# A change to a kernel

A Trainium2 kernel in raw Bass. Each change is traced through the code before it is run; then its result is given, and at the end why.

## The inputs

From the reference program:

~~~python
kernel_name = 'mk_adaln_attn_ffn_d2_seqx_r4_dc7b98'
~~~

The reference program's inputs, by name, type and shape:

~~~text
x: float32 [2, 1024, 256]
condB_tauraws: float32 [2]
cond_256: float32 [2, 64]
condB_bn2: float32 [2]
cond_1024: float32 [2, 256]
itok_B_0_2: int32 [2]
condB_zX: float32 [2]
condB_zY: float32 [2]
condB_zR: float32 [2]
itok_B_0_7: int32 [2]
L0_cond_tau_ctx: float32 []
L0_cond_Wg: float32 [256, 512]
L0_cond_bg: float32 [256]
L0_cond_Wn1: float32 [64, 256]
L0_cond_bn1: float32 [64]
L0_cond_Wsoma: float32 [256, 256]
L0_cond_bsoma: float32 [256]
L0_cond_Wtemp: float32 [256, 256]
L0_cond_btemp: float32 [256]
L0_cond_Wout: float32 [256, 256]
L0_cond_gamma: float32 [256]
L0_cond_beta: float32 [256]
L0_attn_ln1_w: float32 [256]
L0_attn_ln1_b: float32 [256]
L0_attn_in_proj_w: float32 [1160, 256]
L0_attn_conv_w: float32 [640, 4]
L0_attn_conv_b: float32 [640]
L0_attn_dt_bias: float32 [8]
L0_attn_A_log: float32 [8]
L0_attn_D: float32 [8]
L0_attn_norm_w: float32 [512]
L0_attn_out_proj_w: float32 [256, 512]
L0_attn_ln2_w: float32 [256]
L0_attn_ln2_b: float32 [256]
L0_attn_mlp_w1: float32 [1024, 256]
L0_attn_mlp_b1: float32 [1024]
L0_attn_mlp_w2: float32 [256, 1024]
L0_attn_mlp_b2: float32 [256]
L0_cond2_W1: float32 [256, 64]
L0_cond2_b1: float32 [64]
L0_cond2_v: float32 [64]
L0_ffn_keys: float32 [16, 256]
L0_ffn_w1: float32 [16, 1024, 256]
L0_ffn_b1: float32 [16, 1024]
L0_ffn_w2: float32 [16, 256, 1024]
L0_ffn_b2: float32 [16, 256]
L0_ffn_rw: float32 [16, 256]
L0_ffn_rb: float32 [16]
L1_attn_Wq: float32 [256, 256]
L1_attn_Wk: float32 [256, 256]
L1_attn_Wv: float32 [256, 256]
L1_attn_Wo: float32 [256, 256]
L1_attn_lambda_q1: float32 [32]
L1_attn_lambda_k1: float32 [32]
L1_attn_lambda_q2: float32 [32]
L1_attn_lambda_k2: float32 [32]
L1_attn_gamma: float32 [64]
L1_cond2_weight: float32 [8, 256, 256]
L1_cond2_bias: float32 [8, 256]
L1_ffn_wg: float32 [256, 8]
L1_ffn_w1: float32 [8, 256, 1024]
L1_ffn_b1: float32 [8, 1024]
L1_ffn_w2: float32 [8, 1024, 256]
L1_ffn_b2: float32 [8, 256]
~~~

## The kernel

This version passes the check below. Parts that the changes do not touch are left out, as marked.

~~~python
from contextlib import ExitStack
import numpy as np
import concourse.bass as bass
from concourse import mybir
F32 = mybir.dt.float32
I32 = mybir.dt.int32
U32 = mybir.dt.uint32
BF16 = mybir.dt.bfloat16
F32R = mybir.dt.float32r
ALU = mybir.AluOpType
ACT = mybir.ActivationFunctionType
AX = mybir.AxisListType
STAGE = "y"
B, T, E = 2, 1024, 256
N = B * T
P = 128
NT = N // P
TB = T // P
# ... lines 19 to 21 left out
HID = 64
# ... lines 23 to 25 left out
FB = FF // P
# ... lines 27 to 37 left out
CONSTS = [("ident", 128), ("le", 128), ("gt", 128), ("lt", 128), ("ones", 128), ("lap", 512), ("penp", 128),
          ("pens", 128), ("penc", 128), ("delta8", 64), ("penb", 24), ("iota", 16), ("cntp", 8), ("causal", 128)]
# ... lines 40 to 48 left out
def shape_constants():
# ... lines 50 to 55 left out
    put("ident", (r == q) * 1.0)
# ... lines 57 to 69 left out
    put("delta8", np.broadcast_to(np.eye(8), (P, 8, 8)))
# ... lines 71 to 77 left out
def cond_phase(nc, k):
    ps, c = k.ps, k.col
    with ExitStack() as ctx:
        def sb(name, shape, dt=F32):
            return ctx.enter_context(nc.sbuf_tensor(name, shape, dt))
# ... lines 83 to 101 left out
        def _(sp):
# ... lines 103 to 107 left out
            sp.dma_start(k.rows[:, :], k.d["rows"].partition_broadcast(P)).then_inc(k.s_rows, 16)
# ... lines 109 to 113 left out
            sp.dma_start(k.X[:, :, 0:E], k.d["x"].rearrange("(i p) e -> p i e", p=P)).then_inc(k.s_x, 16)
# ... lines 115 to 172 left out
        def _(act):
            act.wait_ge(k.s_rows, 16)
            nc.scalar.activation(tmp[:, 0:3], k.rows[:, 0:3], ACT.Exp).then_inc(k.c_tau, 1)
            act.wait_ge(k.c_bdiff, 2)
            nc.scalar.activation(bw[:, :, :], bw[:, :, :], ACT.Exp).then_inc(k.c_bexp, 1)
            act.wait_ge(k.s_small, 32)
            def evac(g, out, func, bias, m=P):
                act.wait_ge(k.c_mm, g + 1)
                nc.scalar.activation(out, ps[0:m, g % 8, :], func, bias=bias).then_inc(k.c_evac, 1)
# ... lines 182 to 195 left out
            for r in range(2):
                act.wait_ge(k.c_var, r + 1)
                nc.scalar.activation(rstd[:, :], mv[:, :, 1], ACT.Sqrt, bias=k.eps[:, 0:1]).then_inc(k.c_sd, 1)
        @block.vector
        def _(dve):
            then = chain(k, dve, "dve")
            nc.vector.memset(k.eps[:, :], EPS).then_inc(k.c_init, 1)
            nc.vector.memset(k.X[:, :, E:E + 1], 1.0).then_inc(k.c_init, 1)
# ... lines 204 to 206 left out
            then(nc.vector.reciprocal(alpha[:, :], tmp[:, 3:6]))
# ... lines 208 to 213 left out
            for d in range(2):
                nc.vector.tensor_scalar(w2b[:, d, :], k.const("ones")[0:HID], c("wn2", d)[0:HID], None,
# ... lines 216 to 218 left out
            for b in range(B):
                tok = slice(b * T, (b + 1) * T)
                for f in range(EB):
                    nc.vector.tensor_tensor_scan(ctxT[:, f, tok], alpha[:, 2:3].to_broadcast([P, T]), xT[:, f, tok],
# ... lines 223 to 225 left out
            then(nc.vector.reciprocal(tmp[:, 2:4], tmp[:, 0:2]))
            for d in range(2):
                then(nc.vector.tensor_tensor(bw[:, :, d], bw[:, :, d], tmp[:, 2:4], ALU.mult))
            for b in range(B):
# ... lines 230 to 234 left out
                for f in (1, 0):
                    for d in range(2):
                        then(nc.vector.scalar_tensor_tensor(modT[:, d, f, tok], modT[:, d, 0, tok], 0.5,
                                                            gatT[:, f, tok], ALU.add, ALU.mult))
                        then(nc.vector.tensor_tensor_scan(modT[:, d, f, tok], alpha[:, d:d + 1].to_broadcast([P, T]),
# ... lines 240 to 257 left out
            then(nc.vector.reciprocal(rstd[:, :], rstd[:, :]))
# ... lines 259 to 270 left out
            then(nc.vector.reciprocal(rstd[:, :], rstd[:, :]))
# ... lines 272 to 275 left out
        def _(pool):
            pool.wait_ge(k.s_rows, 16)
            for q in range(4):
                r = k.res0[:, 4 * q:4 * q + 4, :]
                pool.wait_ge(k.c_norm, 4 * (q + 1))
                nc.gpsimd.tensor_tensor(r, r, k.row("gamma", 0, E).unsqueeze(1).to_broadcast([P, 4, E]),
                                        ALU.mult).then_inc(k.c_aff, 1)
                pool.wait_ge(k.c_aff, 2 * q + 1)
                nc.gpsimd.tensor_tensor(r, r, k.row("beta", 0, E).unsqueeze(1).to_broadcast([P, 4, E]),
# ... lines 285 to 287 left out
    def then(ins):
        count[0] += 1
        ins.then_inc(sem, 1)
        eng.wait_ge(sem, count[0])
    return then
def transpose_phase(nc, k, src, dst, wname, bname, s):
    with nc.Block() as block:
        @block.tensor
        def _(pe):
            for g in range(NW * EB):
                w, f = g // EB, g % EB
                for j in range(4):
                    last = nc.tensor.transpose(k.ps[:, g, j * P:(j + 1) * P], src[:, 4 * w + j, f * P:(f + 1) * P],
                                               k.const("ident"))
                last.then_inc(s["mm"], 1)
        def evacuate(eng, which):
            for g in range(which, NW * EB, 2):
# ... lines 305 to 309 left out
                elif bname is None:
                    if which:
                        nc.vector.tensor_scalar(out, k.ps[:, g, :], k.col(wname, f), None, ALU.mult)
                    else:
                        nc.scalar.activation(out, k.ps[:, g, :], ACT.Copy, scale=k.col(wname, f))
                elif which:
                    nc.vector.tensor_scalar(out, k.ps[:, g, :], k.col(wname, f), k.col(bname, f), ALU.mult, ALU.add)
                else:
                    nc.scalar.activation(out, k.ps[:, g, :], ACT.Identity, bias=k.col(bname, f),
# ... lines 319 to 325 left out
def inproj_phase(nc, k):
    ps = k.ps
    with ExitStack() as ctx:
        def sb(name, shape, dt=F32):
            return ctx.enter_context(nc.sbuf_tensor(name, shape, dt))
        pre = sb("pre", [P, 2, B, T + 3])
# ... lines 332 to 335 left out
        def _(pe):
# ... lines 337 to 352 left out
            nc.tensor.matmul(ps[:, DT, 0:P], k.const("le"), k.dtA[:, :], start=True, stop=True)
            nc.tensor.matmul(ps[0:DS, DT, P:2 * P], k.const("ones", 0, DS), k.dtA[:, :], start=False, stop=True,
                             skip_group_check=True).then_inc(k.i_cs, 1)
        @block.scalar
        def _(act):
            then = chain(k, act, "act")
            nc.scalar.activation(k.expA[:, :], k.row("alog", 0, NH), ACT.Exp).then_inc(k.i_expA, 1)
            act.wait_ge(k.i_abs, 1)
            then(nc.scalar.activation(z[:, 1, :], z[:, 1, :], ACT.Exp))
            nc.scalar.activation(z[:, 2, :], z[:, 1, :], ACT.Ln, bias=1.0).then_inc(k.i_ln, 1)
# ... lines 363 to 377 left out
            nc.scalar.activation(k.ecs[:, :], ps[:, DT, 0:P], ACT.Exp)
            nc.scalar.activation(k.etot[:, :], ps[0:DS, DT, P:2 * P], ACT.Exp)
        @block.vector
        def _(dve):
# ... lines 382 to 385 left out
            then(nc.vector.tensor_tensor(z[:, 0, :].rearrange(heads, h=NH), ps[:, DT, 0:P].rearrange(heads, h=NH),
                                         k.row("dtb", 0, NH).unsqueeze(1).to_broadcast([P, NT, NH]), ALU.add))
# ... lines 388 to 394 left out
            then(nc.vector.reciprocal(z[:, 3, :], z[:, 3, :]))
# ... lines 396 to 402 left out
            nc.vector.tensor_tensor(k.dtA[:, :].rearrange(heads, h=NH), z[:, 0, :].rearrange(heads, h=NH),
                                    k.expA[:, :].unsqueeze(1).to_broadcast([P, NT, NH]), ALU.mult).then_inc(k.i_dtA, 1)
            for cb in range(CB):
                dve.wait_ge(k.i_evac, NW * (cb + 1))
                out = k.post[:, cb, :].rearrange("p (b t) -> p b t", b=B)
# ... lines 408 to 420 left out
def ssd_phase(nc, k):
    ps = k.ps
    Z, XT, BC, SEG, YD, YO, S = 0, 1, 2, 3, 5, 6, 7
    with ExitStack() as ctx:
        def sb(name, shape, dt=F32):
            return ctx.enter_context(nc.sbuf_tensor(name, shape, dt))
# ... lines 427 to 444 left out
        def per_head(t, i, p=P, w=HD):
            return t[0:p, i * NH:(i + 1) * NH].unsqueeze(2).to_broadcast([p, NH, w])
        def off(i):
            return i - i // TB
        block = ctx.enter_context(nc.Block())
        @block.tensor
        def _(pe):
            def prepare(i):
# ... lines 453 to 455 left out
                for f in range(4):
                    last = nc.tensor.transpose(ps[:, XT, f * P:(f + 1) * P], k.post[:, f, tok], k.const("ident"))
# ... lines 458 to 460 left out
                nc.tensor.transpose(ps[:, BC, 0:DS], k.post[0:DS, 4, tok], k.const("ident", 0, DS)[0:DS, :])
# ... lines 462 to 466 left out
                for q in range(NH):
                    last = nc.tensor.matmul(ps[:, SEG + q // 4, (q % 4) * P:(q % 4 + 1) * P], G[:, q, :],
                                            k.const("le"), start=(q % 4 == 0), stop=True, skip_group_check=True)
# ... lines 470 to 476 left out
            def combine(i):
                c = i % TB
# ... lines 479 to 487 left out
                if c:
                    pe.wait_ge(k.m_h, i - i // TB)
# ... lines 490 to 493 left out
                if c < TB - 1:
                    pe.wait_ge(k.m_xdd, i + 1)
                    if i:
                        pe.wait_ge(k.m_h, i - i // TB)
# ... lines 498 to 505 left out
        def _(act):
# ... lines 507 to 510 left out
            for i in range(NT):
# ... lines 512 to 520 left out
                nc.scalar.activation(Ex[:, :, :], ps[:, SEG:SEG + 2, :].rearrange("p b (q t) -> p (b q) t", q=4),
                                     ACT.Exp).then_inc(k.m_E, 1)
# ... lines 523 to 530 left out
            nc.scalar.activation(k.rms[:, :], ss[:, :], ACT.Sqrt, bias=k.eps[:, 0:1], scale=1.0 / DI)
        @block.gpsimd
        def _(pool):
            for i in range(NT):
                if i:
                    pool.wait_ge(k.m_seg, i)
                nc.gpsimd.tensor_tensor(G[:, :, :], k.const("gt").unsqueeze(1).to_broadcast([P, NH, P]),
# ... lines 538 to 546 left out
                nc.gpsimd.tensor_tensor(heads(xD[:, i % 2, :]), heads(xst[:, i % 2, :]),
                                        k.row("dskip", 0, NH).unsqueeze(2).to_broadcast([P, NH, HD]),
                                        ALU.mult).then_inc(k.m_xD, 1)
        @block.vector
        def _(dve):
            then = chain(k, dve, "dve")
            def prepare(i):
                dve.wait_ge(k.m_bc, i + 1)
                if i >= 2:
                    dve.wait_ge(k.m_S, i - 1 - (i - 1) // TB)
# ... lines 557 to 559 left out
                nc.vector.tensor_tensor(cbm[:, :], ps[:, BC, P:2 * P], k.const("le"), ALU.mult).then_inc(k.m_bcu, 1)
# ... lines 561 to 564 left out
                nc.vector.tensor_tensor(M[:, i % 2, :, :], Ex[:, :, :],
                                        cbm[:, :].unsqueeze(1).to_broadcast([P, NH, P]), ALU.mult).then_inc(k.m_M, 1)
                dve.wait_ge(k.m_xdt, i + 1)
                nc.vector.tensor_tensor(heads(xdd[:, i % 2, :]), heads(xdt[:, i % 2, :]),
                                        Ex[:, :, P - 1:P].to_broadcast([P, NH, HD]), ALU.mult).then_inc(k.m_xdd, 1)
            def combine(i):
                c, yi = i % TB, y[:, i % 2, :]
# ... lines 572 to 581 left out
                if c == 0:
                    dve.wait_ge(k.m_S, i - i // TB + 1)
                    nc.vector.tensor_copy(h[:, :], ps[0:DS, S, :]).then_inc(k.m_h, 1)
                elif c < TB - 1:
                    then(nc.vector.tensor_tensor(heads(hd[:, :]), heads(h[:, :]), per_head(k.etot, i, p=DS),
                                                 ALU.mult))
                    dve.wait_ge(k.m_S, i - i // TB + 1)
# ... lines 589 to 598 left out
def outproj_phase(nc, k):
    ps = k.ps
    with ExitStack() as ctx:
        def sb(name, shape, dt=F32):
            return ctx.enter_context(nc.sbuf_tensor(name, shape, dt))
# ... lines 604 to 614 left out
        def _(pe):
            def turn(i):
                if i >= 4:
                    pe.wait_ge(k.o_evac, i - 3)
                for f in range(4):
                    last = nc.tensor.transpose(ps[:, TR + i % 4, f * P:(f + 1) * P], k.yg(i)[:, f * P:(f + 1) * P],
                                               k.const("ident"))
# ... lines 622 to 635 left out
        def _(act):
            for i in range(NT):
                act.wait_ge(k.o_tr, i + 1)
                if i >= 3:
                    act.wait_ge(k.o_mm, i - 2)
                nc.scalar.copy(ygT[:, i % 3, :, :], ps[:, TR + i % 4, :].rearrange("p (f t) -> p f t", f=4)
                               ).then_inc(k.o_evac, 1)
            act.wait_ge(k.o_var, 1)
            nc.scalar.activation(rstd[:, :], mv[:, :, 1], ACT.Sqrt, bias=k.eps[:, 0:1]).then_inc(k.o_sd, 1)
        @block.vector
        def _(dve):
            then = chain(k, dve, "dve")
            then(nc.vector.reciprocal(k.rms[:, :], k.rms[:, :]))
            for i in range(NT):
                dve.wait_ge(k.o_mm, i + 1)
                nc.vector.scalar_tensor_tensor(k.res0[:, i, :], ps[:, OUT + i % 4, 0:E], k.rms[:, i:i + 1],
                                               k.res0[:, i, :], ALU.mult, ALU.add).then_inc(k.o_x, 1)
                dve.wait_ge(k.o_x, i + 1)
                then(nc.vector.bn_stats(stats[:, i, :], k.res0[:, i, :]))
                last = nc.vector.bn_aggr(mv[:, i, :], stats[:, i, :])
            last.then_inc(k.o_var, 1)
            dve.wait_ge(k.o_sd, 1)
            then(nc.vector.reciprocal(rstd[:, :], rstd[:, :]))
            for i in range(NT):
                nc.vector.tensor_scalar(k.hn[:, i, :], k.res0[:, i, :], mv[:, i, 0:1], rstd[:, i:i + 1],
                                        ALU.subtract, ALU.mult)
        @block.gpsimd
        def _(pool):
            for q in range(4):
                pool.wait_ge(k.o_x, 4 * (q + 1))
                r, xs = k.res0[:, 4 * q:4 * q + 4, :], k.X[:, 4 * q:4 * q + 4, 0:E]
                nc.gpsimd.tensor_tensor(xs, xs, r, ALU.add).then_inc(k.o_add, 1)
                pool.wait_ge(k.o_add, q + 1)
                nc.gpsimd.tensor_tensor(xs, xs, k.row("mlpb2", 0, E).unsqueeze(1).to_broadcast([P, 4, E]), ALU.add)
def mlp_phase(nc, k):
    ps = k.ps
    with ExitStack() as ctx:
        hid = ctx.enter_context(nc.sbuf_tensor("hid", [P, 2, FB, W], F32))
        block = ctx.enter_context(nc.Block())
        @block.tensor
        def _(pe):
            def up(w):
                for f in range(FB):
                    g = w * FB + f
                    if g >= 4:
                        pe.wait_ge(k.p_act, g - 3)
                    for j in range(EB):
                        last = nc.tensor.matmul(ps[:, g % 4, :], k.mw1[:, j, f * P:(f + 1) * P],
                                                k.hT[:, j, w * W:(w + 1) * W], start=(j == 0), stop=(j == EB - 1))
                    last.then_inc(k.p_up, 1)
            def down(w):
                pe.wait_ge(k.p_act, (w + 1) * FB)
                for t in range(4):
                    i = 4 * w + t
                    if i >= 4:
                        pe.wait_ge(k.p_x, i - 3)
                    for f in range(FB):
                        last = nc.tensor.matmul(ps[:, 4 + t, 0:E], hid[:, w % 2, f, t * P:(t + 1) * P],
                                                k.mw2[:, f, :], start=(f == 0), stop=(f == FB - 1))
                    last.then_inc(k.p_down, 1)
            pe.wait_ge(k.s_mw, 32)
            up(0)
            for w in range(NW):
                if w + 1 < NW:
                    up(w + 1)
                down(w)
        @block.scalar
        def _(act):
            for w in range(NW):
                for f in range(FB):
                    act.wait_ge(k.p_up, w * FB + f + 1)
                    if w >= 2 and f == 0:
                        act.wait_ge(k.p_down, 4 * (w - 1))
                    nc.scalar.activation(hid[:, w % 2, f, :], ps[:, (w * FB + f) % 4, :], ACT.Gelu,
                                         bias=k.col("mlpb1", f)).then_inc(k.p_act, 1)
        @block.vector
        def _(dve):
            for i in range(NT):
                dve.wait_ge(k.p_down, i + 1)
                nc.vector.tensor_tensor(k.X[:, i, 0:E], k.X[:, i, 0:E], ps[:, 4 + i % 4, 0:E],
# ... lines 716 to 722 stand in the diff
        aT = sb("aT", [HID, N])
        vb = sb("vb", [HID, P])
        srow = sb("srow", [P, N])
        srev = sb("srev", [P, T])
        scol = sb("scol", [P, NT])
# ... lines 728 to 745 stand in the diff
        block = ctx.enter_context(nc.Block())
        @block.sync
        def _(sp):
            sp.dma_start(it[:, :], k.d["itok0"].partition_broadcast(P)).then_inc(k.s_it, 16)
        @block.tensor
        def _(pe):
            for w in range(NW):
                if w >= 2:
                    pe.wait_ge(k.q_tanh, w - 1)
                for j in range(EB):
                    last = nc.tensor.matmul(ps[0:HID, A + w % 2, :], k.c2w[:, j, :], k.hT[:, j, w * W:(w + 1) * W],
                                            start=(j == 0), stop=(j == EB - 1))
                last.then_inc(k.q_a, 1)
            pe.wait_ge(k.q_vb, 1)
            for w in range(NW):
                pe.wait_ge(k.q_tanh, w + 1)
                if w >= 2:
                    pe.wait_ge(k.q_srow, w - 1)
                nc.tensor.matmul(ps[:, ROW + w % 2, :], vb[:, :], aT[:, w * W:(w + 1) * W], start=True,
                                 stop=True).then_inc(k.q_row, 1)
            for i in range(NT):
                last = nc.tensor.matmul(ps[:, MISC, i:i + 1], aT[:, i * P:(i + 1) * P], k.col("c2v", 0)[0:HID],
                                        start=(i == 0), stop=True, skip_group_check=True)
            last.then_inc(k.q_col, 1)
            for b in range(B):
                pe.wait_ge(k.q_e8, b + 1)
# ... lines 772 to 788 stand in the diff
            then = chain(k, act, "act")
            for w in range(NW):
                act.wait_ge(k.q_a, w + 1)
                nc.scalar.activation(aT[:, w * W:(w + 1) * W], ps[0:HID, A + w % 2, :], ACT.Tanh,
                                     bias=k.col("c2b1", 0)[0:HID]).then_inc(k.q_tanh, 1)
            for w in range(NW):
                act.wait_ge(k.q_row, w + 1)
# ... lines 796 to 808 stand in the diff
            nc.vector.tensor_scalar(vb[:, :], k.const("ones")[0:HID], k.col("c2v", 0)[0:HID], None,
                                    ALU.mult).then_inc(k.q_vb, 1)
            dve.wait_ge(k.s_it, 16)
            then(nc.vector.tensor_copy(cnt[:, 0:B], it[:, :]))
            then(nc.vector.tensor_scalar(fl[:, 0, 0, :], cnt[:, 0:B], 0.0, None, ALU.is_equal))
            then(nc.vector.tensor_scalar(fl[:, 0, 1, :], cnt[:, 0:B], 1.0, None, ALU.is_equal))
            then(nc.vector.tensor_tensor(fl[:, 0, 2, :], fl[:, 0, 0, :], fl[:, 0, 1, :], ALU.add))
            then(nc.vector.tensor_scalar(fl[:, 0, 2, :], fl[:, 0, 2, :], -1.0, 1.0, ALU.mult, ALU.add))
            then(nc.vector.tensor_scalar(fl[:, 1, :, :], fl[:, 0, :, :], -1.0, None, ALU.mult))
            def blend(out, pieces, b, sign=0, p=P):
                f = lambda q: fl[0:p, sign, q, b:b + 1]
                then(nc.vector.tensor_scalar(out, pieces[0], f(0), None, ALU.mult))
                for q in (1, 2):
                    then(nc.vector.scalar_tensor_tensor(out, pieces[q], f(q), out, ALU.mult, ALU.add))
            then(nc.vector.memset(pm[:, 0:1], NEG))
            then(nc.vector.memset(sm[:, T:T + 1], NEG))
            dve.wait_ge(k.q_col, 1)
            then(nc.vector.tensor_copy(scol[:, :], ps[:, MISC, 0:NT]))
# ... lines 827 to 843 stand in the diff
                then(nc.vector.tensor_tensor(srev[:, :], pm[:, 0:T], sm[:, 1:T + 1], ALU.max))
                blend(negm[:, :], (pm[:, 1:T + 1], sm[:, 0:T], srev[:, :]), b, sign=1)
# ... lines 846 to 857 stand in the diff
                then(nc.vector.tensor_scalar(srev[:, TB:2 * TB], k.const("cntp", 0, TB), 0.0, T - 1.0, ALU.mult,
# ... lines 859 to 873 stand in the diff
def route_phase(nc, k):
    ps = k.ps
    KK, LG, TR, CNT, BO = 0, 1, 2, 6, 7
    with ExitStack() as ctx:
        def sb(name, shape, dt=F32):
            return ctx.enter_context(nc.sbuf_tensor(name, shape, dt))
        k2 = sb("k2", [P, EB, E0])
        G = sb("Gr", [P, EB, E0])
        rb = sb("rbk", [P, E0])
        lg = sb("lg", [P, NT, E0])
        v8 = sb("v8", [P, NT, 8])
        i8 = sb("i8", [P, NT, 8], U32)
        fi = sb("fi", [P, NT, 8])
        w4 = sb("w4", [P, NT, TOPK])
        den = sb("den4", [P, NT])
        oh = sb("oh", [P, NT, E0])
        wd = sb("wd", [P, NT, E0])
        wT = sb("wT", [E0, N])
        a = sb("act", [1, E0, NB])
        rk = sb("rk", [1, E0, NB])
        nj = sb("nj", [1, 6, E0])
        big = sb("big", [1, E0 * NB * NB])
        lst = sb("lst", [1, E0, NB])
        perm = sb("perm", [1, E0, E0])
        jf = sb("jf", [1, JT["blk"] + E0 * NB])
        block = ctx.enter_context(nc.Block())
        @block.tensor
        def _(pe):
            pe.wait_ge(k.r_k2, 1)
            for j in range(EB):
                last = nc.tensor.matmul(ps[:, KK, 0:E0], k.const("ones"), k2[:, j, :], start=(j == 0),
                                        stop=(j == EB - 1))
            last.then_inc(k.r_kk, 1)
            pe.wait_ge(k.r_G, 1)
            for i in range(NT):
                for j in range(EB):
                    last = nc.tensor.matmul(ps[:, LG, i * E0:(i + 1) * E0], k.hT[:, j, i * P:(i + 1) * P], G[:, j, :],
                                            start=(i == 0 and j == 0), stop=(j == EB - 1), skip_group_check=True)
            last.then_inc(k.r_lg, 1)
            pe.wait_ge(k.r_wd, 1)
            nc.tensor.matmul(ps[:, CNT, 0:NT * E0], k.const("ones"), k.wE[:, :, :].rearrange("p e i -> p (e i)"),
                             start=True, stop=True).then_inc(k.r_cnt, 1)
            for g in range(NW):
                for t in range(4):
                    last = nc.tensor.transpose(ps[0:E0, TR + g, t * P:(t + 1) * P], wd[:, 4 * g + t, :],
                                               k.const("ident"))
                last.then_inc(k.r_tr, 1)
            for i in range(NT):
                if i % 4 == 0:
                    pe.wait_ge(k.r_wT, i // 4 + 1)
                bank = BO if i % 2 else LG
                if i >= 2:
                    pe.wait_ge(k.r_b2, i - 1)
                nc.tensor.matmul(ps[:, bank, 0:E], wT[:, i * P:(i + 1) * P], k.b2a[:, :], start=True,
                                 stop=True).then_inc(k.r_bo, 1)
        @block.scalar
        def _(act):
            act.wait_ge(k.r_v, 1)
            nc.scalar.activation(w4[:, :, :], w4[:, :, :], ACT.Exp).then_inc(k.r_exp, 1)
            for g in range(NW):
                act.wait_ge(k.r_tr, g + 1)
                nc.scalar.copy(wT[:, g * W:(g + 1) * W], ps[0:E0, TR + g, :]).then_inc(k.r_wT, 1)
        @block.gpsimd
        def _(pool):
            for j in range(EB):
                nc.gpsimd.tensor_copy(k.hTh[:, j, :], k.hT[:, j, :]).then_inc(k.r_hi, 1)
            pool.wait_ge(k.r_lg, 1)
            for j in range(EB):
                pool.wait_ge(k.r_hi, j + 1)
                nc.gpsimd.tensor_tensor(k.hTl[:, j, :], k.hT[:, j, :], k.hTh[:, j, :], ALU.subtract)
        @block.vector
        def _(dve):
            then = chain(k, dve, "dve")
            nc.vector.tensor_tensor(k2[:, :, :], k.keysT[:, :, :], k.keysT[:, :, :], ALU.mult).then_inc(k.r_k2, 1)
            nc.vector.scalar_tensor_tensor(G[:, :, :], k.keysT[:, :, :], 2.0, k.rwT[:, :, :], ALU.mult,
                                           ALU.add).then_inc(k.r_G, 1)
            dve.wait_ge(k.r_kk, 1)
            then(nc.vector.tensor_tensor(rb[:, :], k.row("rb", 0, E0), ps[:, KK, 0:E0], ALU.subtract))
            dve.wait_ge(k.r_lg, 1)
            then(nc.vector.tensor_tensor(lg[:, :, :], ps[:, LG, 0:NT * E0].rearrange("p (i e) -> p i e", e=E0),
                                         rb[:, :].unsqueeze(1).to_broadcast([P, NT, E0]), ALU.add))
# ... lines 955 to 959 left out
            nc.vector.tensor_tensor(w4[:, :, :], v8[:, :, 0:TOPK], v8[:, :, 0:1].to_broadcast([P, NT, TOPK]),
# ... lines 961 to 964 left out
            then(nc.vector.tensor_reduce(den[:, :], w4[:, :, :], AX.X, ALU.add))
            then(nc.vector.reciprocal(den[:, :], den[:, :]))
            then(nc.vector.tensor_tensor(w4[:, :, :], w4[:, :, :], den[:, :].unsqueeze(2).to_broadcast([P, NT, TOPK]),
                                         ALU.mult))
            then(nc.vector.memset(wd[:, :, :], 0.0))
            for q in range(TOPK):
                wide = lambda ap: ap.to_broadcast([P, NT, E0])
                then(nc.vector.tensor_tensor(oh[:, :, :], k.const("iota", 0, E0).unsqueeze(1).to_broadcast([P, NT, E0]),
# ... lines 973 to 978 left out
            then(nc.vector.tensor_reduce(a[:, :, :], sums, AX.X, ALU.add))
            then(nc.vector.tensor_scalar(a[:, :, :], a[:, :, :], 0.0, None, ALU.is_gt))
            then(nc.vector.tensor_reduce(nj[:, 0, :], a[:, :, :], AX.X, ALU.add))
# ... lines 982 to 984 left out
            iota = k.const("iota", 0, E0)[0:1]
            eq = big[:, 0:E0 * NB * NB].rearrange("p (e r b) -> p e r b", e=E0, r=NB)
            then(nc.vector.tensor_tensor(a[:, :, :], a[:, :, :], iota[:, 0:NB].unsqueeze(1).to_broadcast([1, E0, NB]),
                                         ALU.mult))
            for e in range(E0):
                then(nc.vector.tensor_tensor(eq[:, e], rk[:, e:e + 1, :].to_broadcast([1, NB, NB]),
                                             iota[:, 0:NB].unsqueeze(2).to_broadcast([1, NB, NB]), ALU.is_equal))
                then(nc.vector.tensor_tensor(eq[:, e], eq[:, e], a[:, e:e + 1, :].to_broadcast([1, NB, NB]), ALU.mult))
            then(nc.vector.tensor_reduce(lst[:, :, :], eq, AX.X, ALU.add))
# ... lines 994 to 1002 left out
            then(nc.vector.tensor_tensor(pm, nj[:, 2:3, :].to_broadcast([1, E0, E0]),
                                         iota.unsqueeze(2).to_broadcast([1, E0, E0]), ALU.is_equal))
            pick = big[:, 0:E0 * E0].rearrange("p (s e) -> p s e", e=E0)
            def permute(out, values):
                then(nc.vector.tensor_tensor(pick, pm, values.to_broadcast([1, E0, E0]), ALU.mult))
                then(nc.vector.tensor_reduce(out, pick, AX.X, ALU.add))
            permute(jf[:, JT["sel"]:JT["sel"] + E0], iota.unsqueeze(1))
            permute(jf[:, JT["n"]:JT["n"] + E0], nj[:, 0:1, :])
            for q in range(NB):
                permute(jf[:, JT["blk"] + q:JT["blk"] + E0 * NB:NB], lst[:, :, q].unsqueeze(1))
# ... lines 1013 to 1015 left out
            then(nc.vector.tensor_reduce(jf[:, JT["pairs"]:JT["pairs"] + 1], nj[:, 3, 0:E0 // 2], AX.X, ALU.add))
# ... lines 1017 to 1025 left out
            for i in range(NT):
                dve.wait_ge(k.r_bo, i + 1)
                nc.vector.tensor_tensor(k.X[:, i, 0:E], k.X[:, i, 0:E], ps[:, BO if i % 2 else LG, 0:E],
# ... lines 1029 to 1031 left out
        last = nc.tensor.matmul(out, lhs[a], rhs[b], start=(start and n == 0), stop=(stop and n == 2), **kw)
    return last
def experts_phase(nc, k):
    ps = k.ps
    with ExitStack() as ctx:
        def sb(name, shape, dt=F32):
            return ctx.enter_context(nc.sbuf_tensor(name, shape, dt))
# ... lines 1039 to 1121 left out
        def _(act):
# ... lines 1123 to 1128 left out
            def job(n, q, blk, p, sel):
                act.wait_ge(k.e_split, p * 6 + (3 * q + 9))
                for f in range(FB):
# ... lines 1132 to 1134 left out
                    nc.scalar.activation(hid[:, f, :], ps[:, f // 2, (f % 2) * JOB:(f % 2 + 1) * JOB], ACT.Gelu,
                                         bias=b1[q][:, f:f + 1]).then_inc(k.e_act, 1)
            jobs(act, job, high_parts)
        @block.vector
        def _(dve):
            dve.sem_inc(k.e_y, TILES)
            dve.sem_inc(k.e_lo, PAIRS)
            X2 = k.X[:, :, :].rearrange("p i e -> p (i e)")
# ... lines 1143 to 1164 left out
def laplace_phase(nc, k):
    ps = k.ps
    with ExitStack() as ctx:
        def sb(name, shape, dt=F32):
            return ctx.enter_context(nc.sbuf_tensor(name, shape, dt))
        nb = sb("nb", [P, EB, N])
        du = k.att[:, :, :].rearrange("p i e -> p (i e)").rearrange("p (f n) -> p f n", f=EB)
        z = sb("zc", [P, 2, B])
# ... lines 1173 to 1179 left out
        def _(pe):
            for w in range(NW):
                for f in range(EB):
                    for j in range(EB):
                        last = nc.tensor.matmul(ps[:, EB * w + f, :],
                                                k.const("lap", j * E + f * P, P), k.hT[:, j, w * W:(w + 1) * W],
# ... lines 1186 to 1188 left out
            for w in range(NW):
                for g, wt in ((Q, k.wq), (K, k.wk)):
                    for f in range(EB):
# ... lines 1192 to 1196 left out
                        for j in range(EB):
                            last = nc.tensor.matmul(ps[:, n % 8, :], wt[:, j, f * P:(f + 1) * P],
# ... lines 1199 to 1209 left out
        def _(act):
            for w in range(NW):
                for f in range(EB):
# ... lines 1213 to 1215 left out
                    for s in range(4):
                        r = slice(32 * s, 32 * s + 32)
                        last = nc.scalar.activation(k.qT[r, 4 * f + s, w * W:(w + 1) * W],
                                                    ps[r, (Q + EB * w + f) % 8, :], ACT.Copy, scale=32.0 ** -0.5)
# ... lines 1220 to 1224 left out
        def _(pool):
            for b in range(B):
# ... lines 1227 to 1235 left out
        def _(dve):
            then = chain(k, dve, "dve")
            then(nc.vector.tensor_scalar(z[:, 0, :], k.row("zr", 0, B), -1.0, None, ALU.mult))
            then(nc.vector.scalar_tensor_tensor(z[:, 1, :], k.row("zy", 0, B), -2.0, k.row("zr", 0, B), ALU.mult,
# ... lines 1240 to 1256 left out
def attention_phase(nc, k):
    ps = k.ps
    TR, PV = 4, 6
    with ExitStack() as ctx:
        def sb(name, shape, dt=F32):
            return ctx.enter_context(nc.sbuf_tensor(name, shape, dt))
# ... lines 1263 to 1273 left out
        def unit(n):
            i, h = n // HEADS, n % HEADS
            return i, i % TB, h
# ... lines 1277 to 1289 left out
        def _(pe):
# ... lines 1291 to 1305 left out
            def turn(n):
                pe.wait_ge(k.a_d, n + 1)
                for g, blks in enumerate(groups(n)):
                    if first[n] + g >= 2:
                        pe.wait_ge(k.a_ev, first[n] + g - 1)
                    for j in blks:
                        last = nc.tensor.transpose(ps[:, TR + (first[n] + g) % 2, (j % 4) * P:(j % 4 + 1) * P],
                                                   pr[:, n % 3, 0, j * P:(j + 1) * P], k.const("ident"))
# ... lines 1314 to 1336 left out
        def _(act):
            act.wait_ge(k.a_lam, 1)
            nc.scalar.activation(lam[:, 64:66], lam[:, 64:66], ACT.Exp).then_inc(k.a_lexp, 1)
# ... lines 1340 to 1347 left out
            def exponentials(n, u):
# ... lines 1349 to 1352 left out
                nc.scalar.activation(pr[:, n % 3, u, 0:wide], half(n, u, wide), ACT.Exp, bias=nmax[:, n % 2, u:u + 1],
# ... lines 1354 to 1362 left out
        def _(dve):
            then = chain(k, dve, "dve")
            nc.vector.tensor_copy(identb[:, :], k.const("ident")).then_inc(k.a_mask, 1)
            nc.vector.tensor_copy(maskb[:, :], k.const("causal")).then_inc(k.a_mask, 1)
# ... lines 1367 to 1369 left out
            nc.vector.tensor_reduce(lam[:, 64:66], lam[:, 0:64].rearrange("p (a d) -> p a d", a=2), AX.X,
# ... lines 1371 to 1374 left out
            def largest(n, u):
# ... lines 1376 to 1379 left out
                nc.vector.tensor_reduce(nmax[:, n % 2, u:u + 1], half(n, u, wide), AX.X, ALU.max,
                                        negate=True).then_inc(k.a_max, 1)
            def difference(n):
                wide = (unit(n)[1] + 1) * P
                dve.wait_ge(k.a_exp, 2 * n + 2)
                then(nc.vector.reciprocal(rr[:, 0:1], sums[:, 1, n:n + 1]))
# ... lines 1386 to 1389 left out
            def collect(i):
                dve.wait_ge(k.a_pv, HEADS * (i + 1))
                then(nc.vector.reciprocal(rc[:, :], sums[:, 0, HEADS * i:HEADS * (i + 1)]))
                heads = k.att[:, i, :].rearrange("p (h d) -> p h d", h=HEADS)
                nc.vector.tensor_tensor(heads, ps[:, PV + i % 2, 0:E].rearrange("p (h d) -> p h d", h=HEADS),
                                        rc[:, :].unsqueeze(2).to_broadcast([P, HEADS, 64]),
# ... lines 1396 to 1398 left out
                then(nc.vector.tensor_reduce(k.ms[:, i, :], sq[:, :].rearrange("p (h d) -> p h d", h=HEADS), AX.X,
# ... lines 1400 to 1410 left out
def attention_norm_phase(nc, k):
    with nc.Block() as block:
        @block.scalar
        def _(act):
            nc.scalar.activation(k.ms[:, :, :], k.ms[:, :, :], ACT.Sqrt, bias=k.eps[:, 0:1],
                                 scale=1.0 / 64).then_inc(k.n_sd, 1)
        @block.vector
        def _(dve):
            then = chain(k, dve, "dve")
            dve.wait_ge(k.n_sd, 1)
            then(nc.vector.reciprocal(k.ms[:, :, :], k.ms[:, :, :]))
            then(nc.vector.tensor_scalar(k.ms[:, :, :], k.ms[:, :, :], 1.0 - LAMBDA_INIT, None, ALU.mult))
            heads = k.att[:, :, :].rearrange("p i (h d) -> p (i h) d", h=HEADS)
            scale = k.ms[:, :, :].rearrange("p i h -> p (i h)").unsqueeze(2).to_broadcast([P, NT * HEADS, 64])
# ... lines 1425 to 1427 left out
        def _(pool):
            pool.wait_ge(k.n_1, 1)
            heads = k.att[:, :, :].rearrange("p i (h d) -> p (i h) d", h=HEADS)
            scale = k.ms[:, :, :].rearrange("p i h -> p (i h)").unsqueeze(2).to_broadcast([P, NT * HEADS, 64])
            half = NT * HEADS // 2
            nc.gpsimd.tensor_tensor(heads[:, half:], heads[:, half:], scale[:, half:], ALU.mult)
def attention_out_phase(nc, k):
    with nc.Block() as block:
# ... lines 1436 to 1445 left out
        def _(dve):
            for i in range(NT):
                dve.wait_ge(k.n_mm, i + 1)
                nc.vector.tensor_tensor(k.X[:, i, 0:E], k.X[:, i, 0:E], k.ps[:, i % 8, 0:E],
# ... lines 1450 to 1453 left out
def subject_phase(nc, k):
    ps = k.ps
    with ExitStack() as ctx:
        def sb(name, shape, dt=F32):
            return ctx.enter_context(nc.sbuf_tensor(name, shape, dt))
        it = sb("it1", [1, B], I32)
        ws = sb("ws", [P, B, EB, E])
        bs = sb("bs", [P, B, EB])
# ... lines 1462 to 1477 left out
        def _(sp):
            sp.dma_start(it[:, :], k.d["itok1"].unsqueeze(0)).then_inc(k.s_it1, 16)
            sp.dma_start(wgt[:, :, :], k.d["wgt"]).then_inc(k.s_wgt, 16)
            sp.wait_ge(k.s_it1, 16)
            for b in range(B):
# ... lines 1483 to 1486 left out
            sp.dma_start(k.xs.rearrange("(p q) e -> p q e", p=P),
                         zero[:, :].unsqueeze(1).to_broadcast([P, ST, E])).then_inc(k.s_xz, 16)
            sp.wait_ge(k.s_xz, 16)
        @block.tensor
        def _(pe):
            for b in range(B):
# ... lines 1493 to 1507 left out
            for g in range(NT // 2):
                if g >= 6:
                    pe.wait_ge(k.u_row, g - 5)
                for t in range(2):
                    for f in range(EB):
                        last = nc.tensor.transpose(ps[:, 2 + g % 6, t * E + f * P:t * E + (f + 1) * P],
                                                   cT[:, f, (2 * g + t) * P:(2 * g + t + 1) * P], k.const("ident"))
# ... lines 1515 to 1517 left out
            nc.tensor.matmul(ps[:, CUM, 0:P], k.const("lt"), o, start=True, stop=True)
            nc.tensor.matmul(ps[:, CUM, P:2 * P], k.const("ones"), o, start=True, stop=True).then_inc(k.u_cum, 1)
        @block.scalar
        def _(act):
            for w in range(NW):
                for f in range(EB):
                    act.wait_ge(k.u_mm, EB * w + f + 1)
                    nc.scalar.activation(cT[:, f, w * W:(w + 1) * W], ps[:, EB * w + f, :], ACT.Identity,
                                         bias=bs[:, w // 2, f:f + 1]).then_inc(k.u_c, 1)
            act.wait_ge(k.u_sub, 1)
            nc.scalar.activation(lg[:, :, :], lg[:, :, :], ACT.Exp).then_inc(k.u_exp, 1)
# ... lines 1529 to 1533 left out
        def _(dve):
# ... lines 1535 to 1545 left out
            nc.vector.tensor_tensor(lg[:, :, :], lg[:, :, :], v8[:, :, 0:1].to_broadcast(wide),
                                    ALU.subtract).then_inc(k.u_sub, 1)
            then(nc.vector.tensor_copy(ix[:, :], i8[:, :, 0]))
            nc.vector.tensor_tensor(oh[:, :, :], k.const("iota", 0, E1).unsqueeze(1).to_broadcast(wide),
                                    ix[:, :].unsqueeze(2).to_broadcast(wide), ALU.is_equal).then_inc(k.u_oh, 1)
# ... lines 1551 to 1558 left out
            then(nc.vector.tensor_reduce(slot[:, :], base[:, :, :], AX.X, ALU.add))
# ... lines 1560 to 1567 left out
            then(nc.vector.tensor_reduce(tmp[:, :], lg[:, :, :], AX.X, ALU.add))
            then(nc.vector.reciprocal(tmp[:, :], tmp[:, :]))
            nc.vector.tensor_tensor(k.gate[:, :], tmp[:, :], keep[:, :], ALU.mult)
def dispatch_phase(nc, k):
    ps = k.ps
    with ExitStack() as ctx:
# ... lines 1574 to 1593 left out
        def _(pe):
            for g in range(ST // 2):
# ... lines 1596 to 1599 left out
                for f in range(EB):
                    for t in range(2):
                        last = nc.tensor.transpose(ps[:, g % 8, f * 2 * P + t * P:f * 2 * P + (t + 1) * P],
                                                   xr[:, 2 * g + t, f * P:(f + 1) * P], k.const("ident"))
# ... lines 1604 to 1620 left out
def capacity_phase(nc, k):
    ps = k.ps
    chunks = [(0, P), (P, P), (2 * P, CAP - 2 * P)]
    NC = len(chunks)
    with ExitStack() as ctx:
# ... lines 1626 to 1674 left out
        def _(act):
            for e in range(E1):
                for f in range(FB):
# ... lines 1678 to 1680 left out
                    nc.scalar.activation(hid[:, e % 2, f, :], ps[:, (e * FB + f) % 4, 0:CAP], ACT.Relu,
                                         bias=k.col("b1b", e * FB + f)).then_inc(k.f_act, 1)
# ... lines 1683 to 1691 left out
def combine_phase(nc, k):
    with ExitStack() as ctx:
# ... lines 1694 to 1702 left out
        def _(dve):
            for i in range(NT):
                dve.wait_ge(k.s_take[i], 16)
                nc.vector.scalar_tensor_tensor(g[:, i, :], g[:, i, :], k.gate[:, i:i + 1], k.X[:, i, 0:E], ALU.mult,
# ... lines 1707 to 1727 left out
def network(nc, d):
# ... lines 1729 to 1732 left out
    with ExitStack() as ctx:
        def sb(name, shape, dt=F32):
            return ctx.enter_context(nc.sbuf_tensor(name, shape, dt))
        k.cols = sb("cols", [P, NCOL])
        k.rows = sb("rows", [P, NROW])
# ... lines 1738 to 1744 left out
        k.X = sb("X", [P, NT, E + 1])
        k.ps = ctx.enter_context(nc.psum_tensor("ps", [P, 8, W], F32))
# ... lines 1747 to 1749 left out
        k.row = lambda name, at, n=1: piece(k.rows, ROW_AT, name, at, n)
        k.const = lambda name, at=0, n=P: piece(k.consts, CONST_AT, name, at, n)
# ... lines 1752 to 1770 left out
        k.q_tanh, k.q_a, k.q_vb, k.q_srow, k.q_row, k.q_col, k.q_e8 = first("q_tanh q_a q_vb q_srow q_row q_col q_e8")
        k.q_U, k.q_sum, k.q_D, k.q_out, k.q_pool, k.q_ex, k.q_exp = first("q_U q_sum q_D q_out q_pool q_ex q_exp")
# ... lines 1773 to 1775 left out
        with ExitStack() as layer0:
# ... lines 1777 to 1806 left out
            if STAGE == "x1":
                return dump_phase(nc, k, k.X[:, :, 0:E])
            transpose_phase(nc, k, k.X, k.hT, None, None, {"mm": k.t_3})
# ... lines 1810 to 1822 left out
            if STAGE == "x2":
                return dump_phase(nc, k, k.X[:, :, 0:E])
# ... lines 1825 to 1839 left out
        with ExitStack() as layer1:
# ... lines 1841 to 1843 left out
            with ExitStack() as attn:
# ... lines 1845 to 1850 left out
                transpose_phase(nc, k, k.X, k.hT, None, None, {"mm": k.t_5})
# ... lines 1852 to 1856 left out
            if STAGE == "x3":
                return dump_phase(nc, k, k.X[:, :, 0:E])
# ... lines 1859 to 1866 left out
            with nc.sbuf_tensor("rows2", [P, NT, E], F32) as k.rows2:
                transpose_phase(nc, k, k.X, k.hT, None, None, {"mm": k.t_7})
# ... lines 1869 to 1874 left out
def layout(v):
# ... lines 1876 to 1914 left out
    rows = {"tau": [v["condB_tauraws"], v["L0_cond_tau_ctx"]], "bn2": [v["condB_bn2"]], "gamma": [v["L0_cond_gamma"]],
# ... lines 1916 to 1919 left out
    a["rows"] = np.concatenate([x.reshape(-1) for n, _ in ROWS for x in rows[n]])
    a["consts"] = shape_constants()
    return a
def kernel(**inputs):
# ... lines 1924 to 1935 left out
    return r.results[0]["out_0_dram"].reshape(B, T, E)
~~~

## The check

Each version is built for the chip and then run in the instruction-level simulator with its race detector on. The run must end, and the outputs must be finite and agree with the reference within bounds. A version can fail by a data race, a semaphore race, a deadlock, NaN or inf, wrong values, a read of memory that it has not written, or a refusal by the build. The simulator fills memory that was never written with NaN and refuses most reads of bytes that still belong to an earlier tile. The race detector takes semaphore waits and drains, with what follows from them, as order. Queue order serves between TensorE's matmuls and transposes, except in the row-tile case below; on another engine it does not order a compute instruction's write after an earlier compute instruction's read, whatever the distance. It also counts as data races, when nothing orders them, two engines on one PSUM bank and 32-partition quadrant, reads included; two matmuls from different row tiles of one tiling mode into one bank and quadrant; and two Pool instructions in which different Q7 cores both read or both write the same 16 partitions, the cores being counted from each operand's start partition. A wait on an engine's compute instruction covers its earlier compute instructions. Most reads of SBUF or PSUM bytes last written under another tensor's name are refused, padding included.

## Change 1, to the kernel above

~~~diff
--- before.py
+++ after.py
@@ -716,7 +716,8 @@
                                         ALU.add).then_inc(k.p_x, 1)
 def pool_phase(nc, k):
     ps = k.ps
-    A, ROW, MISC, UU, PO = 0, 2, 4, 5, 6
+    A, ROW, MISC, UU = 0, 2, 4, 5
+    PO = (6, 7, 0, 1)
     with ExitStack() as ctx:
         def sb(name, shape, dt=F32):
             return ctx.enter_context(nc.sbuf_tensor(name, shape, dt))
@@ -728,18 +729,18 @@
         pm = sb("pm", [P, T + 1])
         sm = sb("sm", [P, T + 1])
         negm = sb("negm", [P, T])
-        D = sb("D", [P, TB, P])
+        D = sb("D", [P, B, TB, P])
         it = sb("it", [P, B], I32)
         fl = sb("fl", [P, 2, 3, B])
         pen = sb("pen", [P, P])
         pbl = sb("pbl", [8, 8])
         mx = sb("mx", [P, TB])
         mxd = sb("mxd", [8, TB])
-        mxc = sb("mxc", [8, 1])
-        e8 = sb("e8", [P, TB, 8])
-        ex = sb("ex", [P, TB])
-        wt = sb("wt", [8, TB, P])
-        U = sb("U", [8, E + 1])
+        mxc = sb("mxc", [8, B])
+        e8 = sb("e8", [P, B, TB, 8])
+        ex = sb("ex", [P, B, TB])
+        wt = sb("wt", [8, B, TB, P])
+        U = sb("U", [8, B, E + 1])
         cnt = sb("cnt", [P, NT])
         den = sb("den", [P, NT])
         pool_rows = k.pooled
@@ -772,17 +773,17 @@
                 if b:
                     pe.wait_ge(k.q_U, b)
                 for c in range(TB):
-                    last = nc.tensor.matmul(ps[0:8, UU, 0:E + 1], e8[:, c, :], k.X[:, b * TB + c, :],
+                    last = nc.tensor.matmul(ps[0:8, UU, 0:E + 1], e8[:, b, c, :], k.X[:, b * TB + c, :],
                                             start=(c == 0), stop=(c == TB - 1))
                 last.then_inc(k.q_sum, 1)
                 pe.wait_ge(k.q_U, b + 1)
                 pe.wait_ge(k.q_D, b + 1)
                 for c in range(TB):
                     i = b * TB + c
-                    if i >= 2:
-                        pe.wait_ge(k.q_out, i - 1)
-                    nc.tensor.matmul(ps[:, PO + i % 2, 0:E + 1], D[:, c, :], k.X[:, i, :], start=True, stop=False)
-                    nc.tensor.matmul(ps[:, PO + i % 2, 0:E + 1], wt[:, c, :], U[:, :], start=False,
+                    if i >= 4:
+                        pe.wait_ge(k.q_out, i - 3)
+                    nc.tensor.matmul(ps[:, PO[i % 4], 0:E + 1], D[:, b, c, :], k.X[:, i, :], start=True, stop=False)
+                    nc.tensor.matmul(ps[:, PO[i % 4], 0:E + 1], wt[:, b, c, :], U[:, b, :], start=False,
                                      stop=True).then_inc(k.q_pool, 1)
         @block.scalar
         def _(act):
@@ -796,13 +797,12 @@
                 nc.scalar.copy(srow[:, w * W:(w + 1) * W], ps[:, ROW + w % 2, :]).then_inc(k.q_srow, 1)
             for b in range(B):
                 act.wait_ge(k.q_ex, b + 1)
-                then(nc.scalar.activation(ex[:, :], ex[:, :], ACT.Exp))
-                nc.scalar.activation(ex[:, :], ex[:, :], ACT.Copy).then_inc(k.q_exp, 1)
+                nc.scalar.activation(ex[:, b, :], ex[:, b, :], ACT.Exp).then_inc(k.q_exp, 1)
                 act.wait_ge(k.q_dex, b + 1)
                 for c in range(TB):
-                    last = nc.scalar.activation(D[:, c, :], D[:, c, :], ACT.Exp,
+                    last = nc.scalar.activation(D[:, b, c, :], D[:, b, c, :], ACT.Exp,
                                                 bias=scol[:, b * TB + c:b * TB + c + 1])
-                nc.scalar.activation(wt[:, :, :], wt[:, :, :], ACT.Exp, bias=mxc[:, 0:1]).then_inc(k.q_D, 1)
+                nc.scalar.activation(wt[:, b, :, :], wt[:, b, :, :], ACT.Exp, bias=mxc[:, b:b + 1]).then_inc(k.q_D, 1)
         @block.vector
         def _(dve):
             then = chain(k, dve, "dve")
@@ -827,17 +827,14 @@
             for b in range(B):
                 dve.wait_ge(k.q_srow, 2 * (b + 1))
                 s = srow[:, b * T:(b + 1) * T]
-                if b:
-                    dve.wait_ge(k.q_sum, b)
-                    dve.wait_ge(k.q_D, b)
                 then(nc.vector.tensor_reduce(mx[:, :], s.rearrange("p (c t) -> p c t", c=TB), AX.X, ALU.max))
-                nc.vector.tensor_tensor(ex[:, :], scol[:, b * TB:(b + 1) * TB], mx[:, :],
+                nc.vector.tensor_tensor(ex[:, b, :], scol[:, b * TB:(b + 1) * TB], mx[:, :],
                                         ALU.subtract).then_inc(k.q_ex, 1)
+                then(nc.vector.tensor_tensor(mxd[:, :], mx[0:8, :], k.const("ident", 0, 8)[0:8], ALU.mult))
+                then(nc.vector.tensor_reduce(mxc[:, b:b + 1], mxd[:, :], AX.X, ALU.add))
                 dve.wait_ge(k.q_exp, b + 1)
-                nc.vector.tensor_tensor(e8[:, :, :], k.const("delta8", 0, 64).rearrange("p (c q) -> p c q", c=8),
-                                        ex[:, :].unsqueeze(2).to_broadcast([P, TB, 8]), ALU.mult).then_inc(k.q_e8, 1)
-                then(nc.vector.tensor_tensor(mxd[:, :], mx[0:8, :], k.const("ident", 0, 8)[0:8], ALU.mult))
-                then(nc.vector.tensor_reduce(mxc[:, :], mxd[:, :], AX.X, ALU.add))
+                nc.vector.tensor_tensor(e8[:, b, :, :], k.const("delta8", 0, 64).rearrange("p (c q) -> p c q", c=8),
+                                        ex[:, b, :].unsqueeze(2).to_broadcast([P, TB, 8]), ALU.mult).then_inc(k.q_e8, 1)
                 then(nc.vector.tensor_tensor_scan(pm[:, 1:T + 1], s, s, NEG, ALU.max, ALU.max))
                 rev = srow[:, b * T:(b + 1) * T][:, ::-1]
                 then(nc.vector.tensor_tensor_scan(sm[:, 0:T][:, ::-1], rev, rev, NEG, ALU.max, ALU.max))
@@ -846,12 +843,10 @@
                 blend(pen[:, :], (k.const("penp"), k.const("pens"), k.const("penc")), b)
                 pb = k.const("penb", 0, 24)[0:8].rearrange("p (q c) -> p q c", q=3)
                 blend(pbl[:, :], (pb[:, 0, :], pb[:, 1, :], pb[:, 2, :]), b, p=8)
-                if b:
-                    dve.wait_ge(k.q_pool, b * TB)
                 rows = negm[:, :].rearrange("p (c t) -> p c t", c=TB)
-                then(nc.vector.tensor_tensor(D[:, :, :], rows, pen[:, :].unsqueeze(1).to_broadcast([P, TB, P]),
+                then(nc.vector.tensor_tensor(D[:, b, :, :], rows, pen[:, :].unsqueeze(1).to_broadcast([P, TB, P]),
                                              ALU.add))
-                nc.vector.tensor_tensor(wt[:, :, :], rows[0:8], pbl[:, :].unsqueeze(2).to_broadcast([8, TB, P]),
+                nc.vector.tensor_tensor(wt[:, b, :, :], rows[0:8], pbl[:, :].unsqueeze(2).to_broadcast([8, TB, P]),
                                         ALU.add).then_inc(k.q_dex, 1)
                 cb = cnt[:, b * TB:(b + 1) * TB]
                 then(nc.vector.tensor_scalar(srev[:, 0:TB], k.const("cntp", 0, TB), -1.0, T + 1.0, ALU.mult, ALU.add))
@@ -859,15 +854,13 @@
                                              ALU.add))
                 blend(cb, (k.const("cntp", 0, TB), srev[:, 0:TB], srev[:, TB:2 * TB]), b)
                 dve.wait_ge(k.q_sum, b + 1)
-                nc.vector.tensor_copy(U[:, :], ps[0:8, UU, 0:E + 1]).then_inc(k.q_U, 1)
-                for c in range(TB):
-                    i = b * TB + c
-                    dve.wait_ge(k.q_pool, i + 1)
-                    then(nc.vector.tensor_tensor(den[:, i:i + 1], ps[:, PO + i % 2, E:E + 1], cnt[:, i:i + 1],
-                                                 ALU.mult))
-                    then(nc.vector.reciprocal(den[:, i:i + 1], den[:, i:i + 1]))
-                    nc.vector.tensor_scalar(pool_rows[:, i, :], ps[:, PO + i % 2, 0:E], den[:, i:i + 1], None,
-                                            ALU.mult).then_inc(k.q_out, 1)
+                nc.vector.tensor_copy(U[:, b, :], ps[0:8, UU, 0:E + 1]).then_inc(k.q_U, 1)
+            for i in range(NT):
+                dve.wait_ge(k.q_pool, i + 1)
+                then(nc.vector.tensor_tensor(den[:, i:i + 1], ps[:, PO[i % 4], E:E + 1], cnt[:, i:i + 1], ALU.mult))
+                then(nc.vector.reciprocal(den[:, i:i + 1], den[:, i:i + 1]))
+                nc.vector.tensor_scalar(pool_rows[:, i, :], ps[:, PO[i % 4], 0:E], den[:, i:i + 1], None,
+                                        ALU.mult).then_inc(k.q_out, 1)
 JT = dict(sel=0, n=17, base=33, free=49, pairs=66, blk=82)
 JOB = 256
 NB = N // JOB
~~~

### Trace

**Step 1. Hunks in order.**
- Bank table: `PO` goes from base 6 (banks 6, 7) to the tuple `(6, 7, 0, 1)`. Banks 0 and 1 are also `A + w % 2`.
- Allocations: `D`, `e8`, `ex`, `wt` and `U` gain a dimension `B`, and `mxc` becomes `[8, B]`. Growth per partition is 4096 (`D`) + 256 (`e8`) + 32 (`ex`) + 4096 (`wt`) + 1028 (`U`) + 4 (`mxc`) bytes.
- Tensor queue: operands are indexed by `b`. The guard becomes `if i >= 4: pe.wait_ge(k.q_out, i - 3)`, and the bank is `PO[i % 4]`.
- Scalar queue: `ex[:, b, :]` is exponentiated once with the increment of `q_exp`; the Copy is gone. `D`, `wt` and `mxc` are indexed by `b`.
- Vector queue, first part: the waits `q_sum, b` and `q_D, b` go, and the `mxd`/`mxc` lines move above the `q_exp` wait.
- Vector queue, second part: the wait `q_pool, b * TB` goes; `D` and `wt` are written per `b`.
- Vector queue, last part: `U` is per `b`. The loop that drains `PO` leaves the `b` loop and becomes `for i in range(NT)` after it.

**Step 2. Banks 0 and 1.** Does a `PO` matmul into bank 0 meet a Tanh still reading `ps[0:HID, A + w % 2, :]`? The Tensor queue has passed `pe.wait_ge(k.q_tanh, w + 1)` with w = 3, so all four Tanh instructions are complete before any `PO` matmul. The first matmul of each pair has `start=True`, so it does not add to the old `A` sums. That wait closes the aliasing.

**Step 3. Scalar hunk.** `ex` for b is written by Vector with `q_ex`, and Scalar waits on `q_ex, b + 1`. The activation works in place and raises `q_exp` by one for each `b`, as the Copy did, so Vector's `q_exp, b + 1` still counts correctly: 1, then 2. `mxc[:, b:b + 1]` is written under `then` before `q_dex` is raised, and Scalar waits on `q_dex, b + 1` before reading it. The last activation, on `wt`, raises `q_D` and covers the earlier ones on `D`.

**Step 4. Removed Vector waits.** `q_sum, b` and `q_D, b` protected `e8` and `mxc` from being overwritten in trip 1, and `q_pool, b * TB` protected `D` and `wt`. Each of these has its own slice for `b` now, so trip 1 writes bytes that trip 0's readers do not touch. `mx` and `mxd` stay shared, but both are read only by Vector, and later `then` waits cover those reads. `negm` is read by the `wt` instruction of trip 0, and the `then` instructions on `srev` that follow it cover that read before trip 1 rewrites `negm`. No hazard comes from these removals.

**Step 5. The moved drain loop.** What raises `q_out`, and when? The only printed increment is `.then_inc(k.q_out, 1)` in `for i in range(NT)`, now after the whole `b` loop. Vector reaches it only after trips b = 0 and b = 1.

Vector, b = 0: it waits for `q_sum` 1, copies `U[:, 0, :]`, and raises `q_U` to 1. It then goes straight on to b = 1.

Tensor, b = 0: it waits for `q_e8` 1, runs eight matmuls into UU, and raises `q_sum` to 1. It waits for `q_U` 1 and `q_D` 1, and both come. Then:
- i = 0 to 3: no wait; banks 6, 7, 0, 1; `q_pool` reaches 4.
- i = 4 (c = 4, still b = 0): `pe.wait_ge(k.q_out, 1)`.

Vector, b = 1: `q_srow` 4 and `q_exp` 2 come from Scalar, whose trip 1 depends on Vector's `q_ex` and `q_dex` only. Vector raises `q_e8` to 2 and `q_dex` to 2, then reaches `dve.wait_ge(k.q_sum, b + 1)`, that is `q_sum` 2.

**Step 6. Can either wait be met?** The second `q_sum` increment is in the Tensor queue's trip b = 1, after its i = 4, 5, 6, 7 of trip 0. Tensor is in order there and stands at `q_out` ≥ 1. Vector stands at `q_sum` ≥ 2, and its first `q_out` increment lies beyond that wait. `q_out` is 0 and `q_sum` is 1, so each queue waits on the other. Scalar finishes trip 1 and can raise neither semaphore.

Could the four banks be enough to pass? Tensor would need eight free banks to leave trip 0 without a drain, and `PO` has four entries. The old code drained inside trip b, so `q_out` moved while Tensor was in the same trip; that is what has gone. The cycle does not depend on timing.

**Step 7. Remaining places.** The drain loop's reads use `PO[i % 4]`, matching the writes, and the guard i − 3 is the right count for four banks had the loop been reached. `U[:, b, :]` is written by Vector before `q_U` b + 1, which Tensor waits on. The new operands are slices of SBUF tensors with partitions in dim 0 as before. About 9.3 KiB of growth cannot be summed against the limit, because many allocations are left out.

**Step 8. Weighing.** The certain fault is the cycle: Tensor at i = 4 on `q_out` ≥ 1, Vector in trip b = 1 on `q_sum` ≥ 2. It is met on every schedule. No data race shows in the changed lines before it, and a refusal for space is possible but nothing printed supports it. The forecast is that the run hangs in the pooling phase.

Verdict before the run: it deadlocks (chance of passing: 2 in 100).

### Result

The version deadlocked.

~~~text
DeadlockException: Deadlock detected!
simulate(): machine quiescent with 49 timeline(s) still parked — deadlock:
  core 0 I-3263: parked on SemWait { wait: SyncWait { sync_type: semaphore, id: 218, ant_name: Some("q_out"), wait_mode: sem_ge_imm, wait_value: Some(1), wait_reg: None }, receive_overhead_ns: 29 }
  core 0 I-3472: parked on SemWait { wait: SyncWait { sync_type: semaphore, id: 216, ant_name: Some("q_sum"), wait_mode: sem_ge_imm, wait_value: Some(2), wait_reg: None }, receive_overhead_ns: 7 }
[cut]
~~~

## Trying a fix

Steps 5 and 6 hold: I-3263 is Tensor at i = 4, parked on `q_out` ≥ 1, and I-3472 is Vector in trip b = 1, parked on `q_sum` ≥ 2. Tensor must issue both sum groups before pooling, which keeps the moved drain. The message is cut.

~~~diff
--- before.py
+++ after.py
@@ -777,4 +777,5 @@
                                             start=(c == 0), stop=(c == TB - 1))
                 last.then_inc(k.q_sum, 1)
+            for b in range(B):
                 pe.wait_ge(k.q_U, b + 1)
                 pe.wait_ge(k.q_D, b + 1)
~~~

Tensor's second sum group now needs only `q_e8` 2 and `q_U` 1, which Vector raises before it waits on `q_sum` 2. Vector then reaches the drain and raises `q_out`. UU is still guarded by `q_U`, the four `PO` banks by i - 3, and the other operands have their own slices. No space is added. A race that the deadlock hid is the remaining risk, and none shows in the printed lines. Chance of passing: 92 in 100.

The patched version passed the check.

The run confirms that the cycle is gone and that no race it hid fails the check; it was not run on a chip. The patch cures the fault. It gives up an overlap: the first pooling pairs now wait behind `q_e8` 2 as well. "Tensor must issue both sum groups before pooling" is too strong: the second group need only precede the `q_out` wait at i = 4.

## Why change 1 failed

The rule comes from the code: a wait blocks its queue, so two queues hang when each one's awaited increment lies behind the other's wait. Before the change, Vector drained each batch inside its own trip of the `b` loop, so `q_out` rose while Tensor was in the same trip. A chip would hang too, since no timing or space choice enters.

The trace in hindsight. Steps 5 and 6, which decide the case, hold. The growth recounts to 4096 + 256 + 32 + 4096 + 1028 + 4 = 9512 bytes, about 9.3 KiB as step 7 has it. Step 7 left the space total open because of left-out allocations; the patched version, which keeps these allocations, settles that they fit. It also settles for the simulator the removed waits of step 4 and the bank reuse of step 2, though no run tested either hunk alone.

To carry over. When a consumer's drain loop is moved out of a per-batch loop, check whether the producer's queue can reach every increment that the consumer awaits ahead of the drain, those of later batches included, before it runs out of buffers and waits for that drain.
